# A change to a kernel

A Trainium2 kernel in raw Bass. Each change is traced through the code before it is run; then its result is given, and at the end why.

## The inputs

From the reference program:

~~~python
kernel_name = 'mk_lm_tower_d1_tok_ids2048_r4_551424'
~~~

The reference program's inputs, by name, type and shape:

~~~text
x: int32 [4, 512]
L0_tok_W: float32 [32000, 512]
L0_tok_delta_values: float32 [32768]
L0_tok_token_indices: int32 [64]
L0_attn_norm_w: float32 [512]
L0_attn_in_proj_w: float32 [6448, 512]
L0_attn_conv_w: float32 [3072, 4]
L0_attn_conv_b: float32 [3072]
L0_attn_dt_bias: float32 [48]
L0_attn_A_log: float32 [48]
L0_attn_D_param: float32 [48]
L0_attn_inner_norm_w: float32 [3072]
L0_attn_out_proj_w: float32 [512, 3072]
L0_attn_conv_state: float32 [1, 3072, 3]
L0_attn_ssm_state: float32 [1, 48, 128, 64]
L0_ffn_w1: float32 [2048, 512]
L0_ffn_g1: float32 [512]
L0_ffn_w2: float32 [2048, 512]
L0_ffn_g2: float32 [512]
L0_ffn_w3: float32 [512, 2048]
L0_ffn_g3: float32 [2048]
~~~

## The kernel

This version passes the check below. Parts that the changes do not touch are left out, as marked.

~~~python
from contextlib import ExitStack
import numpy as np
import concourse.bass as bass
from concourse import mybir
F32 = mybir.dt.float32
F32R = mybir.dt.float32r
BF16 = mybir.dt.bfloat16
I32 = mybir.dt.int32
ALU = mybir.AluOpType
ACT = mybir.ActivationFunctionType
AX = mybir.AxisListType
P = 128
VOCAB, DIM, TRAINED = 32000, 512, 64
BATCH, SEQ = 4, 512
TOKENS = BATCH * SEQ
TILES = TOKENS // P
KT = DIM // P
HEADS, HEAD, STATE, TAPS = 48, 64, 128, 4
INNER = HEADS * HEAD
GH = 4
GC = GH * HEAD
GROUPS = HEADS // GH
GT = GC // P
CHUNKS = SEQ // P
SLOTS = BATCH * CHUNKS
HIDDEN = 2048
HT = HIDDEN // P
EPS_NORM, EPS_RMS, EPS_BIT = 1e-5, 1e-5, 1e-8
MAGIC = 12582912.0
RSQRT_GUESS = 1597463007.0
WCOLS = 2048
def newton_rsqrt(eng, sem, count, y, v, t, steps=3):
# ... lines 33 to 44 left out
def embed(nc, d, k):
    with ExitStack() as ctx:
        def sb(name, shape, dt=F32):
            return ctx.enter_context(nc.sbuf_tensor(name, shape, dt))
        def sem(name):
            return ctx.enter_context(nc.semaphore(name))
# ... lines 51 to 75 left out
        loaded, ids_ready, chain = sem("em_loaded"), sem("em_ids"), sem("em_chain")
# ... lines 77 to 85 left out
        n_w = 3 * HIDDEN * DIM // P // WCOLS
# ... lines 87 to 89 left out
        def _(sp):
            sp.dma_start(id_col[:, :], d["id_col"]).then_inc(loaded, 16)
            sp.dma_start(tok[:, :], d["tok"]).then_inc(loaded, 16)
            sp.dma_start(id_row, d["id_row"].partition_broadcast(TRAINED)).then_inc(loaded, 16)
            sp.dma_start(delta[:, :], d["delta"]).then_inc(loaded, 16)
            sp.dma_start(norm_row[:, :], d["norm_w"].partition_broadcast(P)).then_inc(loaded, 16)
            sp.dma_start(k["ident"][:, :], d["ident"]).then_inc(loaded, 16)
            sp.dma_start(k["bcd_raw"][:, :, :], d["w_bcd"]).then_inc(bcd_loaded, 16)
            def chunk(n):
                if n >= 2:
                    sp.wait_ge(w_summed, n - 1)
                sp.dma_start(w_raw[:, n % 2, :], d["w_ffn"][n]).then_inc(w_loaded[n % 2], 16)
# ... lines 102 to 124 left out
        def _(act):
            act.wait_ge(bcd_loaded, 16)
            act.activation(k["bcd_hi"][:, :, :], k["bcd_raw"][:, :, :], ACT.Identity).then_inc(bcd_hi_done, 1)
            def sizes(n):
# ... lines 129 to 169 left out
        def _(dve):
# ... lines 171 to 180 left out
            dve.wait_ge(loaded, 6 * 16)
# ... lines 182 to 194 left out
            for t in range(TILES):
# ... lines 196 to 198 left out
                dve.tensor_tensor(h0[:, t, :], h0[:, t, :], p_delta[t % 4][:, :], ALU.add).then_inc(added, 1)
# ... lines 200 to 213 left out
            link(dve.tensor_scalar(ms[:, :], ms[:, :], EPS_RMS, None, ALU.add))
# ... lines 215 to 229 left out
def decays(nc, d, k):
    with ExitStack() as ctx:
        def sb(name, shape, dt=F32):
            return ctx.enter_context(nc.sbuf_tensor(name, shape, dt))
        def sem(name):
            return ctx.enter_context(nc.semaphore(name))
# ... lines 236 to 245 left out
        pick_last = sb("pick_last", [P, P])
        dt_bias = sb("dt_bias", [HEADS, 1])
# ... lines 248 to 254 stand in the diff
        p_cb = ctx.enter_context(nc.psum_tensor("p_cb", [P, 4, P], F32))
# ... lines 256 to 259 left out
        loaded, biases = sem("bd_loaded"), sem("bd_biases")
# ... lines 261 to 266 left out
        sizes, mean_done, ln_in, ln_done = sem("bd_sizes"), sem("bd_mean"), sem("bd_lnin"), sem("bd_ln")
        block = ctx.enter_context(nc.Block())
        @block.sync
        def _(sp):
            for to, of in ((dt_bias[:, :], d["dt_bias"]), (a_log[:, :], d["a_log"])):
                sp.dma_start(to, of).then_inc(biases, 16)
# ... lines 273 to 280 stand in the diff
            sp.wait_ge(hi_ready, 1)
# ... lines 282 to 289 left out
        def _(pe):
# ... lines 291 to 305 left out
            pe.wait_ge(sizes, 1)
            pe.matmul(p_cq[0][:, 0:3], ones, sum3[:, :], start=True, stop=True).then_inc(mean_done, 1)
# ... lines 308 to 337 left out
        def _(act):
# ... lines 339 to 349 left out
            act.activation(soft[:, :], soft[:, :], ACT.Exp, scale=-1.0).then_inc(steps_a, 1)
# ... lines 351 to 353 left out
            act.activation(k["ath"][:, :], den[:, :], ACT.Ln).then_inc(ln_done, 1)
# ... lines 355 to 369 left out
            act.wait_ge(diff_ready, 2)
# ... lines 371 to 377 stand in the diff
            dve.tensor_reduce(sum3[:, :], k["w_sum"][:, :].rearrange("p (w c) -> p w c", w=3), AX.X, ALU.add
                              ).then_inc(sizes, 1)
# ... lines 380 to 391 stand in the diff
            dve.tensor_scalar(k["ath"][:, :], k["ath"][:, :], 0.5 / 127.0, None, ALU.mult)
            dve.wait_ge(steps_a, 4)
            dve.scalar_tensor_tensor(out=soft[:, :], in0=dt_pre[:, :], scalar=0.0, in1=soft[:, :],
                                     op0=ALU.max, op1=ALU.add).then_inc(steps_v, 1)
# ... lines 396 to 398 left out
            def mask_cb(b):
                dve.wait_ge(cb_done, b + 1)
                dve.tensor_tensor(k["cb"][:, b * CHUNKS:(b + 1) * CHUNKS, :], p_cb[:, :, :],
                                  tri[:, :].unsqueeze(1).to_broadcast([P, CHUNKS, P]), ALU.mult
# ... lines 403 to 408 left out
            dve.tensor_tensor_scan(cum[:, :], dt_pre[:, :], soft[:, :], 0.0, ALU.mult, ALU.add).then_inc(cum_ready, 1)
# ... lines 410 to 427 left out
def mixer(nc, d, k):
    with ExitStack() as ctx:
        def sb(name, shape, dt=F32):
# ... lines 431 to 442 stand in the diff
        conv = sb("conv", [P, GT, SEQ])
        th_x = sb("th_x", [P, SEQ])
        z2 = sb("z2", [P, 2, GT, SEQ])
# ... lines 446 to 454 left out
        gate = sb("gate", [P, GT, P])
        g_hi = sb("g_hi", [P, 2, GT, P], F32R)
        g_lo = sb("g_lo", [P, 2, GT, P], F32R)
# ... lines 458 to 463 left out
        p_yt = bank("p_yt", [P, 512])
# ... lines 465 to 470 stand in the diff
        par_done = sem("par")
        tables_done = sem("tables")
        proj_done = sem("proj")
        raw_done, tap_done = sem("raw"), sem("tap")
# ... lines 475 to 483 left out
        def wait(eng, s, per_group, g, local, unit=1):
            v = count(per_group, g, local)
# ... lines 486 to 491 stand in the diff
            for s in range(-4, SLOTS):
                body(0, s)
            with eng.Fori(1, GROUPS - 1) as g:
                for s in range(SLOTS):
                    body(g, s)
            for s in range(SLOTS + 2):
                body(GROUPS - 1, s)
        def kind(s):
            return (s + 4) // 4, s % 4, s % 4 < GT
        def x_count(i, j):
            return GT * i + j + 1
        def state_count(i, q):
            return (CHUNKS - 1) * i + min(q + 1, CHUNKS - 1)
        block = ctx.enter_context(nc.Block())
# ... lines 506 to 513 stand in the diff
                gg = g + s // SLOTS
                heads = bass.ds(gg * GH, GH)
                sp.dma_start(k["rows"][0:2, s % 2, :].bitcast(F32).rearrange("r (h t) -> r h t", h=GH),
                             d["cum"][:, heads, at]).then_inc(rows_in[s % 2], 16)
                for part in range(2):
                    sp.dma_start(k["cols"][2 + part * GH:2 + (part + 1) * GH, s % 2, :].bitcast(F32),
# ... lines 520 to 543 stand in the diff
                for p, (w, x, before) in enumerate(passes):
                    if before is not None:
# ... lines 546 to 550 left out
            def body(g, s):
# ... lines 552 to 557 left out
                if exists(g, s + 4):
                    i, j, is_x = kind(s)
                    b = i % BATCH
                    if i % BATCH == 0:
                        wait(pe, w_lo_done, 6, g, (6 if i else 0) + j + 1)
                    if is_x:
                        wait(pe, z_done, 8, g, x_count(i - 1, j))
                    else:
                        wait(pe, raw_done, 8, g, x_count(i, j - GT))
                        wait(pe, tap_done, 8, g, x_count(i, j - GT))
# ... lines 568 to 572 left out
                if exists(g, s - 2):
                    wait(pe, acc_done, 16, g, s - 2)
                    y_hi, y_lo = ([y_part[:, s % 2, c, :] for c in range(GT)] for y_part in (g_hi, g_lo))
                    w_hi, w_lo = ([w[:, c, :] for c in range(GT)] for w in (wo_hi, wo_lo))
# ... lines 577 to 586 left out
                if exists(g, s):
                    wait(pe, y_done, 16, g, s)
                    if q == 0:
# ... lines 590 to 592 left out
                        wait(pe, xtok_done, 8, g, x_count(i, GT - 1))
# ... lines 594 to 596 left out
                    at = slice((s % SLOTS) * P, (s % SLOTS + 1) * P)
# ... lines 598 to 610 left out
                if q < CHUNKS - 1 and exists(g, s):
                    wait(pe, xdec_done, 12, g, state_count(i, q))
                    wait(pe, h_done, 12, g, state_count(i, q) - 1)
                    pe.matmul(p_s[:, 0:GC], k["b_tok"][:, s % SLOTS, :],
                              x_dec[:, :, :].rearrange("p h c -> p (h c)"), start=True, stop=True
                              ).then_inc(s_done, 1)
                if exists(g, s - 1):
                    wait(pe, y_done, 16, g, s)
                    wait(pe, gate_done, 16, g, s - 1)
                    for c in range(GT):
                        last = pe.transpose(p_yt[:, c * P:(c + 1) * P], y[:, (s - 1) % 2, c * P:(c + 1) * P],
                                            k["ident"][:, :])
                    last.then_inc(yt_done, 1)
            groups(pe, body)
# ... lines 625 to 631 stand in the diff
                    act.activation(wo_hi[:, n, :], stage[:, n % 2, :], ACT.Identity,
                                   scale=half[:, 6 * n + 5:6 * n + 6]).then_inc(w_hi_done, 1)
                else:
# ... lines 635 to 640 stand in the diff
                        weight_hi(-1, n)
                if exists(g, s + 1):
                    wait(act, d_done, 16, g, s + 2)
                    wait(act, y_mm, 16, g, s)
                    act.activation(m_t[:, (s + 1) % 2, :, :], p_d[:, :, :], ACT.Relu, scale=-1.0).then_inc(relu_done, 1)
                    wait(act, relu_done, 16, g, s + 2)
                    act.activation(m_t[:, (s + 1) % 2, :, :], m_t[:, (s + 1) % 2, :, :], ACT.Exp, scale=-1.0
# ... lines 648 to 652 left out
                if exists(g, s - 1):
# ... lines 654 to 656 left out
                    at = ((s - 1) % SLOTS) * GROUPS + gg
                    act.activation(sq[:, :], y[:, (s - 1) % 2, :], ACT.Square,
                                   accum_out=k["y_sq"][:, bass.ds(at, 1)]).then_inc(sq_done, 1)
                i, j, is_x = kind(s)
                if exists(g, s + 4):
                    wait(act, proj_done, 16, g, 4 * i + j + 1)
                    if is_x:
                        wait(act, conv_done, 24, g, 3 * x_count(i - 1, j))
                        act.activation(pad[:, j, TAPS - 1:], p_proj[j % 2][:, :], ACT.Identity).then_inc(raw_done, 1)
                        wait(act, par_done, 2, g, 2 * (i // BATCH) + 2)
                        wait(act, xt_done, 8, g, x_count(i - 1, j))
                        act.activation(conv[:, j, :], p_proj[j % 2][:, :], ACT.Identity,
                                       bias=half[:, 6 * j + 4:6 * j + 5], scale=half[:, 6 * j + 3:6 * j + 4]
                                       ).then_inc(tap_done, 1)
                    else:
                        wait(act, gate_done, 16, g, 4 * (i - 1))
                        act.activation(z2[:, i % 2, j - GT, :], p_proj[j % 2][:, :], ACT.Tanh, scale=0.5
                                       ).then_inc(zth_done, 1)
                if j in (1, 2) and exists(g, s + 3):
                    wait(act, conv_done, 24, g, 3 * x_count(i, j - 1))
                    wait(act, x_done, 8, g, x_count(i, j - 1) - 1)
                    act.activation(th_x[:, :], conv[:, j - 1, :], ACT.Tanh).then_inc(xth_done, 1)
# ... lines 679 to 682 left out
                if q >= 2 and exists(g, s + 4):
# ... lines 684 to 687 left out
                    wait(act, xdec_done, 12, g, 3 * i)
                    act.activation(x_tok[:, (i + 1) % 2, :, j * P:(j + 1) * P], p_xt[:, :, :], ACT.Identity
# ... lines 690 to 695 stand in the diff
            def weight_lo(g, n):
                wait(dve, w_hi_done, 6, g, 4 + n + 1)
                if n < 2:
                    dve.scalar_tensor_tensor(out=wo_lo[:, n, :], in0=stage[:, n % 2, :],
                                             scalar=half[:, 6 * n + 5:6 * n + 6], in1=wo_hi[:, n, :],
                                             op0=ALU.mult, op1=ALU.subtract).then_inc(w_lo_done, 1)
                else:
                    dve.tensor_tensor(wi_lo[:, n - 2, :, :].rearrange("p c m -> p (c m)"), stage[:, n % 2, :],
# ... lines 704 to 717 stand in the diff
                if s == -4:
                    parameters(0)
# ... lines 720 to 725 left out
                if exists(g, s - 2):
# ... lines 727 to 729 left out
                    wait(dve, z_done, 8, g, x_count(i, GT - 1))
                    dve.tensor_tensor(gate[:, :, :], p_yt[:, 0:GC].rearrange("p (c t) -> p c t", c=GT),
                                      z2[:, i % 2, :, q * P:(q + 1) * P], ALU.mult).then_inc(gate_done, 1)
                i, q = s // CHUNKS, s % CHUNKS
                if q < CHUNKS - 1 and exists(g, s):
                    wait(dve, xtok_done, 8, g, x_count(i, GT - 1))
                    wait(dve, s_done, 12, g, state_count(i, q) - 1)
                    dve.tensor_tensor(x_dec[:, :, :],
                                      x_tok[:, i % 2, q, :].rearrange("p (h c) -> p h c", h=GH),
                                      per_head(k["e_rest"], s % SLOTS, g), ALU.mult).then_inc(xdec_done, 1)
# ... lines 740 to 743 left out
                i, j, is_x = kind(s)
                if j in (2, 3) and exists(g, s + 2):
                    wait(dve, xth_done, 8, g, x_count(i, j - 2))
                    dve.scalar_tensor_tensor(out=conv[:, j - 2, :], in0=th_x[:, :], scalar=1.0,
                                             in1=conv[:, j - 2, :], op0=ALU.add, op1=ALU.mult).then_inc(x_done, 1)
                i, j, is_x = kind(s - 1)
                if s > -4 and exists(g, s + 3):
                    if is_x:
                        n = x_count(i, j)
                        wait(dve, raw_done, 8, g, n)
                        wait(dve, par_done, 2, g, 2 * (i // BATCH) + 2)
                        wait(dve, tap_done, 8, g, n)
                        for tap in range(TAPS - 1):
                            wait(dve, conv_done, 24, g, 3 * (n - 1) + tap)
                            dve.scalar_tensor_tensor(out=conv[:, j, :], in0=pad[:, j, tap:tap + SEQ],
                                                     scalar=half[:, 6 * j + tap:6 * j + tap + 1], in1=conv[:, j, :],
                                                     op0=ALU.mult, op1=ALU.add).then_inc(conv_done, 1)
                    else:
                        n = x_count(i, j - GT)
                        wait(dve, zth_done, 8, g, n)
                        dve.scalar_tensor_tensor(out=z2[:, i % 2, j - GT, :], in0=z2[:, i % 2, j - GT, :], scalar=1.0,
                                                 in1=p_proj[j % 2][:, :], op0=ALU.add, op1=ALU.mult
                                                 ).then_inc(z_done, 1)
                if exists(g, s + 1):
                    wait(dve, e_done, 16, g, s + 2)
                    dve.tensor_tensor(m_t[:, (s + 1) % 2, :, :], m_t[:, (s + 1) % 2, :, :],
                                      k["cb"][:, (s + 1) % SLOTS, :].unsqueeze(1).to_broadcast([P, GH, P]), ALU.mult
# ... lines 771 to 773 left out
                if exists(g, s):
                    t = s % SLOTS
# ... lines 776 to 780 left out
                    if q < CHUNKS - 1:
                        wait(dve, s_done, 12, g, state_count(i, q))
                        wait(dve, hdec_done, 12, g, state_count(i, q))
                        dve.tensor_tensor(h_next[:, :, :], h_dec[:, :, :],
                                          p_s[:, 0:GC].rearrange("p (h c) -> p h c", h=GH), ALU.add
                                          ).then_inc(h_done, 1)
                if exists(g, s - 2):
                    wait(dve, o_done, 16, g, s - 1)
                    t = (s - 2) % SLOTS
                    dve.tensor_tensor(k["acc"][:, t, :], k["acc"][:, t, :], p_o[:, :], ALU.add
                                      ).then_inc(acc_done, 1)
                if exists(g, s):
                    wait(dve, yx_done, 16, g, s + 1)
# ... lines 794 to 799 stand in the diff
                    wait(dve, tap_done, 8, g, 8)
# ... lines 801 to 804 left out
        def _(pool):
            def per_head(e):
                return e.unsqueeze(2).to_broadcast([P, GH, HEAD])
            def body(g, s):
                if not exists(g, s) or s < 0:
                    return
                i, q, t = s // CHUNKS, s % CHUNKS, s % SLOTS
# ... lines 812 to 818 stand in the diff
                    if q == 0:
# ... lines 820 to 830 left out
                pool.tensor_tensor(yv, yv, xd[:, :, :], ALU.add).then_inc(yx_done, 1)
            groups(pool, body)
def ffn(nc, d, k):
    with ExitStack() as ctx:
        def sb(name, shape, dt=F32):
            return ctx.enter_context(nc.sbuf_tensor(name, shape, dt))
        def sem(name):
            return ctx.enter_context(nc.semaphore("ff_" + name))
        h1 = k["acc"]
        n_w = 3 * HIDDEN * DIM // P // WCOLS
        per_w = n_w // 3
        NQ = HIDDEN // DIM
# ... lines 843 to 849 stand in the diff
        stats = sb("ff_stats", [P, TILES, 6])
# ... lines 851 to 874 left out
        p_h = [bank(f"p_h{i}", [P, HH, P], BF16) for i in range(2)]
# ... lines 876 to 883 stand in the diff
        hss_done, u3_ready = sem("hss"), sem("u3r")
# ... lines 885 to 889 left out
        def wait(eng, s, per_tile, t, local=0, unit=1):
            g, k_th = t
            value = (2 * per_tile * unit) * g + (per_tile * k_th + local) * unit
            if isinstance(value, int) and value <= 0:
                return
            eng.wait_ge(s, value)
        def tile(t, off):
            return t[0], t[1] + off
        def exists(t):
            return not isinstance(t[0], int) or 0 <= 2 * t[0] + t[1] < TILES
# ... lines 900 to 911 left out
        def _(sp):
            def residual(n):
# ... lines 914 to 933 stand in the diff
                    wait(sp, res_done, 1, u, 1)
                    sp.dma_start(d["out"][bass.ds(number(u) * P, P), :], res[:, u[1] % 2, :]
# ... lines 936 to 940 left out
        def _(pe):
# ... lines 942 to 948 left out
            def turn_hidden(t, half):
                wait(pe, q3_done, 1, t, 1)
                wait(pe, htc_done, 2, t, half - 1)
                for c in range(HH):
                    at = (half * HH + c) * P
                    last = pe.transpose(p_h[half][:, c, :], q3[:, at:at + P], k["ident_b"][:, :])
                last.then_inc(ht_done, 1)
            def up(t, n):
                wait(pe, qtc_done, 1, t, 1)
                wait(pe, h_done, NQ, t, n - 1)
                for w, p in ((0, p1), (1, p2)):
                    for c in range(KT):
                        at = c * HIDDEN + n * DIM
                        last = pe.matmul(p[n % 2][:, :], q_t[:, t[1] % 2, w * KT + c, :], tern[:, w, at:at + DIM],
                                         start=(c == 0), stop=(c == KT - 1))
                last.then_inc(w12_done, 1)
            def down(t):
                wait(pe, res_done, 1, t)
                for c in range(HT):
                    if c % HH == 0:
                        wait(pe, htc_done, 2, t, 1 + c // HH)
                    last = pe.matmul(p_o[:, :], q3_t[:, c, :], tern[:, 2, c * DIM:(c + 1) * DIM],
# ... lines 971 to 981 stand in the diff
                    if n < 2 and exists(back):
# ... lines 983 to 986 left out
                    down(back)
# ... lines 988 to 997 stand in the diff
                    wait(act, qt_done, 1, t)
                    act.activation(q12[:, w, :], u12[:, w, :], ACT.Copy, bias=-MAGIC).then_inc(q12_done, 1)
# ... lines 1000 to 1003 left out
            def copy_hidden(t, half):
                wait(act, ht_done, 2, t, half + 1)
# ... lines 1006 to 1020 stand in the diff
                    if exists(t):
                        wait(act, w12_done, NQ, t, n + 1)
                        wait(act, deq_done, 1, t, 1)
                        wait(act, h_done, NQ, t, n - 1)
                        act.activation(sw[:, n % 2, :], p1[n % 2][:, :], ACT.Silu,
                                       scale=deq12[:, t[1] % 2, 0:1]).then_inc(sw_done, 1)
# ... lines 1027 to 1036 left out
                if exists(u):
                    wait(act, u3_done, 1, u, 1)
                    wait(act, ht_done, 2, u)
# ... lines 1040 to 1048 stand in the diff
            pool.wait_ge(g3_loaded, 16)
            def body(t):
                if not exists(t):
                    return
                for n in range(NQ):
# ... lines 1054 to 1056 left out
                    pool.tensor_tensor(u3[:, t[1] % 2, at], h[:, t[1] % 2, at], g3[:, at], ALU.mult
# ... lines 1058 to 1060 left out
        def _(dve):
# ... lines 1062 to 1065 left out
                ins.then_inc(first, 1)
                dve.wait_ge(first, n_first)
# ... lines 1068 to 1078 stand in the diff
                                         in1=resid[:, t % AHEAD, :], op0=ALU.mult, op1=ALU.add).then_inc(h1_done, 1)
                if t:
                    dve.wait_ge(h1_done, t)
                    dve.bn_stats(stats[:, t - 1, :], h1[:, t - 1, :]).then_inc(first, 1)
                    n_first += 1
            dve.wait_ge(h1_done, TILES)
            link(dve.bn_stats(stats[:, TILES - 1, :], h1[:, TILES - 1, :]))
# ... lines 1086 to 1089 left out
            link(dve.tensor_scalar(v[:, :], mv[:, :, 1], EPS_NORM, None, ALU.add))
# ... lines 1091 to 1095 left out
            link(dve.tensor_scalar(ms[:, :], ms[:, :], EPS_BIT, None, ALU.add))
            n_first = newton_rsqrt(dve, first, n_first, rb[:, :], ms[:, :], tmp[:, :])
            link(dve.tensor_tensor(rn[:, :], rb[:, :], rstd[:, :], ALU.mult))
            dve.wait_ge(loaded, 2 * 16)
            def prepare(t, step):
                def after(n):
                    wait(dve, prep_step, PREP_STEPS, t, n)
                def col(a):
                    return a[:, bass.ds(number(t), 1)]
                if step < 2:
                    w = step
                    wait(dve, q12_done, 2, t)
                    dve.scalar_tensor_tensor(out=u12[:, w, :], in0=h1_of(t), scalar=col(minus_mean),
                                             in1=g12[:, w, :], op0=ALU.add, op1=ALU.mult).then_inc(prep_step, 1)
                elif step == 2:
# ... lines 1111 to 1113 left out
                elif step == 3:
# ... lines 1115 to 1122 left out
                elif step == 5:
                    dve.reciprocal(scale12[:, :], top12[:, :]).then_inc(prep_step, 1)
# ... lines 1125 to 1135 left out
            def hidden(t, step):
# ... lines 1137 to 1154 left out
                elif step < 13 and step % 3 == 2:
                    ins = dve.scalar_tensor_tensor(out=t3[:, :], in0=t3[:, :], scalar=-0.5, in1=ms3[:, :],
                                                   op0=ALU.mult, op1=ALU.mult)
                elif step < 13:
                    ins = dve.scalar_tensor_tensor(out=rb3[:, :], in0=t3[:, :], scalar=1.5, in1=rb3[:, :],
                                                   op0=ALU.add, op1=ALU.mult)
                elif step == 13:
                    ins = dve.tensor_scalar(top3[:, :], size3[:, :], rb3[:, 0:1], 1e-4, ALU.mult, ALU.max)
                elif step == 14:
                    ins = dve.reciprocal(scale3[:, :], top3[:, :])
                elif step == 15:
                    ins = dve.tensor_scalar(scale3[:, :], scale3[:, :], 127.0, rb3[:, 0:1], ALU.mult, ALU.mult)
                elif step == 16:
# ... lines 1168 to 1170 left out
                else:
                    dve.tensor_scalar(u3[:, t[1] % 2, :], u3[:, t[1] % 2, :], scale3[:, 0:1], MAGIC,
                                      ALU.mult, ALU.add).then_inc(u3_done, 1)
# ... lines 1174 to 1183 left out
            def result(t):
                wait(dve, o_done, 1, t, 1)
                wait(dve, deq3_done, 1, t, 1)
                g, k_th = t
                if not isinstance(g, int) or k_th >= 2:
                    dve.wait_ge(out_done[k_th % 2], 16 * g + 16 * (k_th // 2))
                dve.scalar_tensor_tensor(out=res[:, t[1] % 2, :], in0=p_o[:, :], scalar=deq3[:, t[1] % 2:t[1] % 2 + 1],
                                         in1=h1_of(t), op0=ALU.mult, op1=ALU.add).then_inc(res_done, 1)
# ... lines 1192 to 1201 stand in the diff
                    if exists(u):
                        for step in steps:
# ... lines 1204 to 1221 left out
                prepare_steps(5)
                hidden_steps(15)
# ... lines 1224 to 1236 stand in the diff
            return ctx.enter_context(nc.sbuf_tensor(name, shape, dt))
        TC = TILES * HEADS
# ... lines 1239 to 1245 stand in the diff
            "ident_b": sb("ident_b", [P, P], BF16),
        }
        with ExitStack() as inner:
            def sbi(name, shape, dt=F32):
                return inner.enter_context(nc.sbuf_tensor(name, shape, dt))
            k.update({
                "x_hi": sbi("x_hi", [P, KT, TOKENS], F32R),
                "x_lo": sbi("x_lo", [P, KT, TOKENS], F32R),
                "b_tok": sbi("b_tok", [P, TILES, P]),
                "c_t": sbi("c_t", [P, TOKENS]),
                "cb": sbi("cb", [P, TILES, P]),
                "e_cum": sbi("e_cum", [P, TC]),
# ... lines 1258 to 1264 stand in the diff
            with ExitStack() as early:
                for name, dt in (("bcd_raw", F32), ("bcd_hi", F32R), ("bcd_lo", F32R)):
# ... lines 1267 to 1271 left out
def layouts(x, L0_tok_W, L0_tok_delta_values, L0_tok_token_indices, L0_attn_norm_w, L0_attn_in_proj_w,
# ... lines 1273 to 1277 left out
    turned = c(w.T).reshape(KT, P, w.shape[0]).transpose(1, 0, 2)
    z, xc = turned[:, :, :INNER], turned[:, :, INNER:2 * INNER]
    w_in = np.stack([xc.reshape(P, KT, GROUPS, GT, P), z.reshape(P, KT, GROUPS, GT, P)], 3)
    w_in = w_in.transpose(2, 3, 4, 0, 1, 5).reshape(GROUPS, 2 * GT, P, KT * P)
# ... lines 1282 to 1284 left out
    per_channel = np.concatenate([np.asarray(L0_attn_conv_w), np.asarray(L0_attn_conv_b)[:, None],
# ... lines 1286 to 1292 stand in the diff
    rows = np.zeros((10, 2, GH, P), np.float32)
# ... lines 1294 to 1298 left out
    return {
        "id_col": c(np.asarray(x).reshape(TILES, P).T),
        "id_row": c(np.asarray(x).reshape(TOKENS)),
        "tok": c(np.asarray(L0_tok_token_indices).reshape(TRAINED, 1)),
        "delta": c(np.asarray(L0_tok_delta_values).reshape(DIM, TRAINED).T),
        "W": c(np.asarray(L0_tok_W)),
        "norm_w": c(np.asarray(L0_attn_norm_w)),
        "w_in": c(w_in), "w_bcd": c(w_bcd), "params": c(params),
        "w_out": c(np.asarray(L0_attn_out_proj_w).T).reshape(GROUPS, GT, P, DIM),
        "dt_bias": c(np.asarray(L0_attn_dt_bias).reshape(HEADS, 1)),
        "a_log": c(np.asarray(L0_attn_A_log).reshape(HEADS, 1)),
        "D": c(np.asarray(L0_attn_D_param)),
        "h_first": c(first),
        "w_ffn": c(np.concatenate([kmajor(L0_ffn_w1, KT), kmajor(L0_ffn_w2, KT), kmajor(L0_ffn_w3, HT)], 0)),
        "g12": c(np.stack([np.asarray(L0_ffn_g1), np.asarray(L0_ffn_g2)])),
        "g3": c(np.asarray(L0_ffn_g3)),
# ... lines 1315 to 1319 left out
        "rows": rows.reshape(10, 2, GH * P), "cols": cols,
# ... lines 1321 to 1334 left out
~~~

## The check

Each version is built for the chip and then run in the instruction-level simulator with its race detector on. The run must end, and the outputs must be finite and agree with the reference within bounds. A version can fail by a data race, a semaphore race, a deadlock, NaN or inf, wrong values, a read of memory that it has not written, or a refusal by the build. The simulator fills memory that was never written with NaN and refuses most reads of bytes that still belong to an earlier tile.

## Change 1, to the kernel above

~~~diff
--- before.py
+++ after.py
@@ -248,7 +248,7 @@
         a_log = sb("a_log", [HEADS, 1])
         neg_a = sb("neg_a", [HEADS, 1])
         ones = k["c_t"][:, 0:P]
-        sum3, s3, den = (sb(n, [P, 3]) for n in ("sum3", "s3", "den"))
+        sum3, s3, inv3, den = (sb(n, [P, 3]) for n in ("sum3", "s3", "inv3", "den"))
         rows_f = soft[0:10, 0:2 * GH * P].rearrange("r (n c) -> r n c", n=2)
         cols_f = soft[0:10, 2 * GH * P:2 * GH * P + 2 * P].rearrange("r (n c) -> r n c", n=2)
         p_proj = [ctx.enter_context(nc.psum_tensor(f"p_bcd{i}", [P, SEQ], F32)) for i in range(2)]
@@ -273,8 +273,7 @@
             for to, of in ((ones, d["ones"]), (tri[:, :], d["tri"]),
                            (pick_last[:, :], d["pick_last"]),
                            (rows_f, d["rows"]), (cols_f, d["cols"]),
-                           (k["d_row"][:, :], d["D"].partition_broadcast(P)),
-                           (k["params"][:, :, :], d["params"])):
+                           (k["d_row"][:, :], d["D"].partition_broadcast(P))):
                 sp.dma_start(to, of).then_inc(loaded, 16)
             sp.wait_ge(steps_v, 1)
             sp.dma_start(dt_pre[:, :], d["keep"].partition_broadcast(HEADS)).then_inc(keep_in, 16)
@@ -371,7 +370,7 @@
             act.activation(k["e_rest"][:, :], k["e_rest"][:, :], ACT.Exp)
         @block.vector
         def _(dve):
-            dve.wait_ge(loaded, 7 * 16)
+            dve.wait_ge(loaded, 6 * 16)
             dve.tensor_copy(k["ident_b"][:, :], k["ident"][:, :]).then_inc(consts, 1)
             dve.tensor_copy(k["rows"][:, :, :], rows_f).then_inc(consts, 1)
             dve.tensor_copy(k["cols"][:, :, :], cols_f).then_inc(consts, 1)
@@ -380,12 +379,14 @@
             dve.wait_ge(mean_done, 1)
             dve.tensor_scalar(s3[:, :], p_cq[0][:, 0:3], 1.0 / (HIDDEN * DIM), None, ALU.mult).then_inc(sizes, 1)
             dve.wait_ge(sizes, 2)
-            dve.tensor_scalar(k["inv3"][:, :], s3[:, :], EPS_BIT, None, ALU.add).then_inc(sizes, 1)
+            dve.tensor_scalar(inv3[:, :], s3[:, :], EPS_BIT, None, ALU.add).then_inc(sizes, 1)
             dve.tensor_scalar(den[:, :], s3[:, :], -1.0, 1.0, ALU.mult, ALU.add).then_inc(sizes, 1)
             dve.wait_ge(sizes, 4)
-            dve.reciprocal(k["inv3"][:, :], k["inv3"][:, :])
+            dve.reciprocal(inv3[:, :], inv3[:, :]).then_inc(sizes, 1)
             dve.reciprocal(den[:, :], den[:, :]).then_inc(sizes, 1)
-            dve.wait_ge(sizes, 5)
+            dve.wait_ge(sizes, 6)
+            dve.tensor_copy(k["inv_all"][:, :].rearrange("p (w c) -> p w c", w=3),
+                            inv3[:, :].unsqueeze(2).to_broadcast([P, 3, GROUPS // 3]))
             dve.scalar_tensor_tensor(out=den[:, :], in0=s3[:, :], scalar=1.0, in1=den[:, :],
                                      op0=ALU.add, op1=ALU.mult).then_inc(ln_in, 1)
             dve.wait_ge(ln_done, 1)
@@ -431,12 +432,16 @@
             return ctx.enter_context(nc.sbuf_tensor(name, shape, dt))
         def sem(name):
             return ctx.enter_context(nc.semaphore("mx_" + name))
+        PIECE = WCOLS // 4
         stage = sb("stage", [P, 2, DIM])
         wi_hi = sb("wi_hi", [P, 2 * GT, KT, P], F32R)
         wi_lo = sb("wi_lo", [P, 2 * GT, KT, P], F32R)
         wo_hi = sb("wo_hi", [P, GT, DIM], F32R)
         wo_lo = sb("wo_lo", [P, GT, DIM], F32R)
         half = sb("half", [P, 12])
+        params = sb("params", [P, 18])
+        inv_now = sb("inv_now", [P, 1])
+        piece = sb("piece", [P, PIECE], BF16)
         d_now = sb("d_now", [P, GH])
         all_now = sb("all_now", [P, TILES, GH])
         pad = sb("pad", [P, GT, TAPS - 1 + SEQ])
@@ -465,6 +470,8 @@
         p_xt = bank("p_xt", [P, CHUNKS, P])
         p_o = bank("p_o", [P, DIM])
         raw_in = [sem(f"raw_in{i}") for i in range(2)]
+        par_in = sem("par_in")
+        tanh_done, piece_done, piece_stored = sem("tanh"), sem("piece"), sem("pstored")
         rows_in = [sem(f"rows_in{i}") for i in range(2)]
         h_in = sem("h_in")
         w_hi_done, w_lo_done = sem("w_hi"), sem("w_lo")
@@ -486,6 +493,7 @@
             if isinstance(v, int) and v <= 0:
                 return
             eng.wait_ge(s, v * unit)
+        PIECE_SLOTS = (4, 7, 13, 15)
         def exists(g, slot):
             return not isinstance(g, int) or 0 <= g * SLOTS + slot < GROUPS * SLOTS
         def groups(eng, body):
@@ -506,8 +514,27 @@
         @block.sync
         def _(sp):
             def load_weights(g, n, src):
-                wait(sp, w_lo_done, 6, g, 4 + n - 2 + 1)
+                if n < 2:
+                    wait(sp, piece_done, 4, g, 0)
+                    wait(sp, w_lo_done, 6, g, 4)
+                elif n < 4:
+                    wait(sp, piece_done, 4, g, n - 1)
+                else:
+                    wait(sp, w_lo_done, 6, g, 4 + n - 1)
                 sp.dma_start(stage[:, n % 2, :], src).then_inc(raw_in[n % 2], 16)
+            def load_piece(g, i):
+                if i >= 2 and not exists(g, SLOTS):
+                    wait(sp, piece_done, 4, g, i - 1)
+                else:
+                    wait(sp, w_lo_done, 6, g, 4 + i + 1 + (2 if i >= 2 else 0))
+                sp.dma_start(stage[:, i % 2, 0:PIECE], d["w_ffn"][g, :, i * PIECE:(i + 1) * PIECE]
+                             ).then_inc(raw_in[i % 2], 16)
+            def store_piece(g, i):
+                wait(sp, piece_done, 4, g, i + 1)
+                sp.dma_start(d["tern"][g, :, i * PIECE // 2:(i + 1) * PIECE // 2], piece[:, :].bitcast(F32)).then_inc(piece_stored, 16)
+            def load_params(g):
+                wait(sp, par_done, 2, g, 0)
+                sp.dma_start(params[:, :], d["params"][g]).then_inc(par_in, 16)
             def load_rows(g, s):
                 wait(sp, d_done, 16, g, s - 1)
                 at = slice((s % SLOTS) * P, (s % SLOTS + 1) * P)
@@ -520,24 +547,45 @@
                                  d["cum"][part, heads, at]).then_inc(rows_in[s % 2], 16)
             def body(g, s):
                 if s == -4:
+                    load_params(0)
                     for n in range(2, 6):
-                        load_weights(-1, n, d["w_in"][0, n - 2])
+                        if n >= 4:
+                            wait(sp, w_lo_done, 6, 0, n - 3)
+                        sp.dma_start(stage[:, n % 2, :], d["w_in"][0, n - 2]).then_inc(raw_in[n % 2], 16)
                     sp.dma_start(h_first[:, :, :], d["h_first"][0]).then_inc(h_in, 16)
                     for n in range(2):
                         load_rows(0, n)
+                if s == 5:
+                    store_piece(g, 0)
+                if s == 8:
+                    store_piece(g, 1)
+                if s == 14:
+                    store_piece(g, 2)
+                if s == 1 and not (isinstance(g, int) and g == 0):
+                    store_piece(g - 1, 3)
+                if s == SLOTS + 1:
+                    store_piece(g, 3)
                 if s == 0:
                     for n in range(2):
                         load_weights(g, n, d["w_out"][g, n])
                 if 0 <= s and exists(g, s + 2):
                     load_rows(g, s + 2)
-                if s in (4, 5, 8, 9) and exists(g, SLOTS):
-                    j = (4, 5, 8, 9).index(s)
+                if s in (2, 3):
+                    load_piece(g, s - 2)
+                if s == 12:
+                    for i in (2, 3):
+                        load_piece(g, i)
+                if s in (6, 8, 9, 10) and exists(g, SLOTS):
+                    j = (6, 8, 9, 10).index(s)
                     load_weights(g, j + 2, d["w_in"][g + 1, j])
+                if s == 4 and exists(g, SLOTS):
+                    load_params(g + 1)
                 if s == 14 and exists(g, SLOTS):
                     wait(sp, y_mm, 16, g, 13)
                     wait(sp, hdec_done, 12, g, 10)
                     sp.dma_start(h_first[:, :, :], d["h_first"][g + 1]).then_inc(h_in, 16)
             groups(sp, body)
+            sp.wait_ge(piece_stored, 16 * 4 * GROUPS)
         @block.tensor
         def _(pe):
             def split_products(out, *passes):
@@ -625,7 +673,7 @@
         @block.scalar
         def _(act):
             def weight_hi(g, n):
-                wait(act, raw_in[n % 2], 3, g, (4 + n) // 2 + 1, 16)
+                wait(act, raw_in[n % 2], 5, g, 2 + (n // 2 + 1 if n < 2 else n // 2 + 2), 16)
                 if n < 2:
                     wait(act, o_done, 16, g, 0)
                     wait(act, par_done, 2, g, 2)
@@ -635,6 +683,12 @@
                     wait(act, proj_done, 16, g, 12 + n - 2 + 1)
                     act.activation(wi_hi[:, n - 2, :, :].rearrange("p c m -> p (c m)"), stage[:, n % 2, :],
                                    ACT.Identity).then_inc(w_hi_done, 1)
+            def piece_tanh(g, i):
+                k_th = (2, 2, 5, 5)[i] if exists(g, SLOTS) or i < 2 else 3
+                wait(act, raw_in[i % 2], 5, g, 2 + k_th, 16)
+                wait(act, tables_done, 3, g, 3)
+                act.activation(stage[:, i % 2, 0:PIECE], stage[:, i % 2, 0:PIECE], ACT.Tanh, scale=inv_now[:, 0:1]
+                               ).then_inc(tanh_done, 1)
             def body(g, s):
                 if s == -4:
                     for n in range(2, 6):
@@ -690,6 +744,8 @@
                                    ).then_inc(xtok_done, 1)
                 if 8 <= s < 12 and exists(g, SLOTS):
                     weight_hi(g, s - 6)
+                if s in PIECE_SLOTS:
+                    piece_tanh(g, PIECE_SLOTS.index(s))
             groups(act, body)
         @block.vector
         def _(dve):
@@ -704,14 +760,20 @@
                                       wi_hi[:, n - 2, :, :].rearrange("p c m -> p (c m)"), ALU.subtract
                                       ).then_inc(w_lo_done, 1)
             def parameters(g):
-                dve.tensor_scalar(half[:, :], k["params"][:, bass.ds(g, 1), 0:12], 0.5, None, ALU.mult
-                                  ).then_inc(par_done, 1)
-                dve.tensor_copy(pad[:, :, 0:TAPS - 1], k["params"][:, bass.ds(g, 1), 12:18]
-                                .rearrange("p g (j t) -> p (g j) t", j=GT)).then_inc(par_done, 1)
+                wait(dve, par_in, 1, g, 1, 16)
+                dve.tensor_scalar(half[:, :], params[:, 0:12], 0.5, None, ALU.mult).then_inc(par_done, 1)
+                dve.tensor_copy(pad[:, :, 0:TAPS - 1], params[:, 12:18].rearrange("p (j t) -> p j t", j=GT)
+                                ).then_inc(par_done, 1)
             def tables(g):
                 dve.tensor_copy(d_now[:, :], k["d_row"][:, bass.ds(g * GH, GH)]).then_inc(tables_done, 1)
                 dve.tensor_copy(all_now[:, :, :], k["e_all"][:, :].rearrange("p (t h) -> p t h", h=HEADS)
                                 [:, :, bass.ds(g * GH, GH)]).then_inc(tables_done, 1)
+                dve.tensor_copy(inv_now[:, :], k["inv_all"][:, bass.ds(g, 1)]).then_inc(tables_done, 1)
+            def round_piece(g, i):
+                wait(dve, tanh_done, 4, g, i + 1)
+                wait(dve, piece_stored, 4, g, i, 16)
+                dve.tensor_scalar(piece[:, :], stage[:, i % 2, 0:PIECE], MAGIC, -MAGIC, ALU.add, ALU.add
+                                  ).then_inc(piece_done, 1)
             def per_head(e, t, g):
                 return e[:, bass.ds(g * GH + t * HEADS, GH)].unsqueeze(2).to_broadcast([P, GH, HEAD])
             def body(g, s):
@@ -794,6 +856,8 @@
                     dve.tensor_tensor(yv, yv, p_y[:, 0, :, :], ALU.add).then_inc(y_done, 1)
                 if 8 <= s < 12 and exists(g, SLOTS):
                     weight_lo(g, s - 6)
+                if s in PIECE_SLOTS:
+                    round_piece(g, PIECE_SLOTS.index(s))
                 if s == 15 and exists(g, SLOTS):
                     tables(g + 1)
                 if s == 10 and exists(g, SLOTS):
@@ -812,7 +876,7 @@
                 wait(pool, xtok_done, 8, g, x_count(i, GT - 1))
                 wait(pool, yx_done, 16, g, s)
                 if s == 0:
-                    wait(pool, tables_done, 2, g, 2)
+                    wait(pool, tables_done, 3, g, 3)
                 pool.tensor_tensor(xd[:, :, :], x_tok[:, i % 2, q, :].rearrange("p (h c) -> p h c", h=GH),
                                    per_head(d_now[:, :]), ALU.mult).then_inc(xd_done, 1)
                 if q < CHUNKS - 1:
@@ -843,7 +907,6 @@
         HH = HT // 2
         tern = sb("tern", [P, 3, KT * HIDDEN], BF16)
         AHEAD = 4
-        raw = sb("ff_raw", [P, AHEAD, WCOLS])
         resid = sb("ff_resid", [P, AHEAD, DIM])
         g12 = sb("g12", [P, 2, DIM])
         g3 = sb("g3", [P, HIDDEN])
@@ -876,8 +939,7 @@
         p_o = bank("p_out", [P, DIM])
         loaded, g3_loaded, first = sem("loaded"), sem("g3_loaded"), sem("first")
         resid_in = [sem(f"resid{i}") for i in range(AHEAD)]
-        raw_in = [sem(f"raw{i}") for i in range(AHEAD)]
-        h1_done, tanh_done, tern_done = sem("h1"), sem("tanh"), sem("tern")
+        h1_done, up_in, down_in = sem("h1"), sem("up_in"), sem("down_in")
         prep_step, u12_done, deq_done = sem("prep_step"), sem("u12"), sem("deq")
         q12_done, qt_done, qtc_done = sem("q12"), sem("qt"), sem("qtc")
         w12_done, sw_done, h_done = sem("w12"), sem("sw"), sem("h")
@@ -914,20 +976,18 @@
                 if n >= AHEAD:
                     sp.wait_ge(h1_done, n - AHEAD + 1)
                 sp.dma_start(resid[:, n % AHEAD, :], d["resid"][n]).then_inc(resid_in[n % AHEAD], 16)
-            def chunk(n):
-                if n >= AHEAD:
-                    sp.wait_ge(tern_done, n - AHEAD + 1)
-                sp.dma_start(raw[:, n % AHEAD, :], d["w_ffn"][n]).then_inc(raw_in[n % AHEAD], 16)
             for n in range(TILES):
                 residual(n)
-                if n >= TILES - AHEAD:
-                    chunk(n - (TILES - AHEAD))
-            for n in range(2):
-                sp.dma_start(g12[:, n, :], d["g12"][n].partition_broadcast(P)).then_inc(loaded, 16)
-            for n in range(AHEAD, n_w):
-                chunk(n)
-                if n == 2 * per_w - 1:
-                    sp.dma_start(g3[:, :], d["g3"].partition_broadcast(P)).then_inc(g3_loaded, 16)
+                if n % 2:
+                    i = n // 2
+                    sp.dma_start(tern[:, i // per_w, (i % per_w) * WCOLS:(i % per_w + 1) * WCOLS].bitcast(F32), d["tern"][i]
+                                 ).then_inc(up_in, 16)
+                if n == 1:
+                    for w in range(2):
+                        sp.dma_start(g12[:, w, :], d["g12"][w].partition_broadcast(P)).then_inc(loaded, 16)
+            sp.dma_start(g3[:, :], d["g3"].partition_broadcast(P)).then_inc(g3_loaded, 16)
+            for i in range(per_w):
+                sp.dma_start(tern[:, 2, i * WCOLS:(i + 1) * WCOLS].bitcast(F32), d["tern"][2 * per_w + i]).then_inc(down_in, 16)
             def body(t):
                 u = tile(t, -3)
                 if exists(u):
@@ -971,11 +1031,11 @@
                                      start=(c == 0), stop=(c == HT - 1))
                 last.then_inc(o_done, 1)
             turn_inputs((0, 0))
-            pe.wait_ge(tern_done, 2 * per_w)
+            pe.wait_ge(up_in, 16 * 2 * per_w)
             def body(t):
                 back = tile(t, -2)
                 if isinstance(t[0], int) and t[1] == 2:
-                    pe.wait_ge(tern_done, n_w)
+                    pe.wait_ge(down_in, 16 * per_w)
                 for n in range(NQ):
                     if exists(t):
                         up(t, n)
@@ -988,10 +1048,6 @@
             slots(pe, body)
         @block.scalar
         def _(act):
-            def squashed(i):
-                act.wait_ge(raw_in[i % AHEAD], 16 * (i // AHEAD + 1))
-                act.activation(raw[:, i % AHEAD, :], raw[:, i % AHEAD, :], ACT.Tanh,
-                               scale=k["inv3"][:, i // per_w:i // per_w + 1]).then_inc(tanh_done, 1)
             def quantised_inputs(t):
                 for w in range(2):
                     wait(act, u12_done, 2, t, w + 1)
@@ -1006,15 +1062,9 @@
                 wait(act, o_done, 1, t)
                 act.activation(q3_t[:, half * HH:(half + 1) * HH, :], p_h[half][:, :, :], ACT.Copy
                                ).then_inc(htc_done, 1)
-            for i in range(2):
-                squashed(i)
             quantised_inputs((0, 0))
             copy_inputs((0, 0))
-            for i in range(2, 4):
-                squashed(i)
             quantised_inputs((0, 1))
-            for i in range(4, 2 * per_w):
-                squashed(i)
             def body(t):
                 back = tile(t, -2)
                 for n in range(NQ):
@@ -1040,9 +1090,6 @@
                     act.activation(q3[:, :], u3[:, u[1] % 2, :], ACT.Copy, bias=-MAGIC).then_inc(q3_done, 1)
                 if exists(tile(t, 2)):
                     quantised_inputs(tile(t, 2))
-                if isinstance(t[0], int) and t[1] < 2:
-                    for i in range(2):
-                        squashed(2 * per_w + 2 * t[1] + i)
             slots(act, body)
         @block.gpsimd
         def _(pool):
@@ -1068,11 +1115,6 @@
             link(dve.tensor_reduce(v[:, :], k["y_sq"][:, :].rearrange("p (t g) -> p t g", g=GROUPS), AX.X, ALU.add))
             link(dve.tensor_scalar(v[:, :], v[:, :], 1.0 / INNER, EPS_RMS, ALU.mult, ALU.add))
             n_first = newton_rsqrt(dve, first, n_first, r[:, :], v[:, :], tmp[:, :])
-            def ternary(i):
-                w = i // per_w
-                dve.wait_ge(tanh_done, i + 1)
-                dve.tensor_scalar(tern[:, w, (i % per_w) * WCOLS:(i % per_w + 1) * WCOLS], raw[:, i % AHEAD, :],
-                                  MAGIC, -MAGIC, ALU.add, ALU.add).then_inc(tern_done, 1)
             for t in range(TILES):
                 dve.wait_ge(resid_in[t % AHEAD], 16 * (t // AHEAD + 1))
                 dve.scalar_tensor_tensor(out=h1[:, t, :], in0=h1[:, t, :], scalar=r[:, t:t + 1],
@@ -1192,10 +1234,6 @@
             for t in range(2):
                 for step in range(9):
                     prepare((0, t), step)
-                for i in range(2 * t, 2 * t + 2):
-                    ternary(i)
-            for i in range(4, 2 * per_w):
-                ternary(i)
             def body(t):
                 u, ahead = tile(t, -1), tile(t, 2)
                 def hidden_steps(*steps):
@@ -1224,13 +1262,11 @@
                 prepare_steps(6)
                 hidden_steps(16, 17)
                 prepare_steps(7, 8)
-                if isinstance(t[0], int) and t[1] < 2:
-                    for i in range(2):
-                        ternary(2 * per_w + 2 * t[1] + i)
             slots(dve, body)
 def build(nc, d):
     d = dict(d)
     d["resid"] = nc.dram_tensor("resid_scratch", [TILES, P, DIM], F32, kind="Internal").ap()
+    d["tern"] = nc.dram_tensor("tern_scratch", [GROUPS, P, WCOLS // 2], F32, kind="Internal").ap()
     d["cum"] = nc.dram_tensor("cum_scratch", [2, HEADS, TOKENS], F32, kind="Internal").ap()
     with ExitStack() as ctx:
         def sb(name, shape, dt=F32):
@@ -1239,7 +1275,7 @@
         k = {
             "acc": sb("acc", [P, TILES, DIM]),
             "w_sum": sb("w_sum", [P, 12]),
-            "inv3": sb("inv3", [P, 3]),
+            "inv_all": sb("inv_all", [P, GROUPS]),
             "ath": sb("ath", [P, 3]),
             "y_sq": sb("y_sq", [P, TILES * GROUPS]),
             "ident": sb("ident_f", [P, P]),
@@ -1258,7 +1294,6 @@
                 "e_all": sbi("e_all", [P, TC]),
                 "e_rest": sbi("e_rest", [P, TC]),
                 "d_row": sbi("d_row", [P, HEADS]),
-                "params": sbi("params", [P, GROUPS, 18]),
                 "rows": sbi("rows", [10, 2, GH * P], F32R),
                 "cols": sbi("cols", [10, 2, P], F32R),
             })
@@ -1286,7 +1321,7 @@
                                   np.asarray(L0_attn_inner_norm_w)[:, None]], 1)
     params = np.concatenate([per_channel.reshape(GROUPS, GT, P, 6).transpose(2, 0, 1, 3).reshape(P, GROUPS, 12),
                              np.asarray(L0_attn_conv_state)[0].reshape(GROUPS, GT, P, 3).transpose(2, 0, 1, 3)
-                             .reshape(P, GROUPS, 6)], 2)
+                             .reshape(P, GROUPS, 6)], 2).transpose(1, 0, 2)
     kmajor = lambda a, n: c(np.asarray(a).T).reshape(n, P, -1).transpose(1, 0, 2).reshape(P, -1, WCOLS).transpose(1, 0, 2)
     first = np.asarray(L0_attn_ssm_state)[0].reshape(GROUPS, GH, STATE, HEAD).transpose(0, 2, 1, 3)
     i = np.arange(P)
~~~

### Trace

1. Hunks in order, constants first: GROUPS = 48/4 = 12, SLOTS = 16, GT = 2, PIECE = 512, `n_w` = 12, `per_w` = 4.
 - decays: new local `inv3`; the `params` load goes; `loaded` target 7*16 to 6*16; `sizes` gains one increment; a copy fills `k["inv_all"]`.
 - mixer buffers: `params`, `inv_now`, `piece`, and semaphores `par_in`, `tanh_done`, `piece_done`, `piece_stored`.
 - SP: `load_weights` waits rewritten; piece loads, piece stores and parameter loads added; first weight loads written out by hand; final wait on `piece_stored`.
 - Scalar: `weight_hi` wait on `raw_in` changed from 3 per group to 5; `piece_tanh` added.
 - Vector: `parameters` reads the new tile; `tables` makes 3 increments; `round_piece` added. Pool's `tables_done` unit becomes 3.
 - ffn: raw chunks, `squashed` and `ternary` go; `tern` is loaded from DRAM with `up_in` and `down_in`.
 - build and layouts: DRAM `tern`, `inv_all` [P, 12], `params` transposed to group first.

2. decays. The loop now has six loads (ones, tri, pick_last, rows, cols, d_row), which matches 6*16. `sizes`: reduce 1, s3 2, inv3 and den 4, both reciprocals 6. `wait_ge(sizes, 6)` precedes the copy, so the in-place reciprocal has completed. The copy has view [P, 3, 4] on both sides. Its reader is in the mixer, a later Block. This closes.

3. Stage loads per parity, in SP order. Before group 0: n = 2, 4 on `raw_in[0]` and n = 3, 5 on `raw_in[1]`, two each. In group g: `w_out` at s = 0 (one each), pieces 0 and 1 at s = 2, 3 (one each), `w_in` n = 2..5 at s = 6, 8, 9, 10 (two each), pieces 2 and 3 at s = 12 (one each). That is five each, with base 2 + 5g.

4. Does the Scalar side ask for those numbers in ordinary groups? `5, g, 2 + (n // 2 + 1 if n < 2 else n // 2 + 2)`: n = 0, 1 give 5g+3; pieces 0, 1 give 5g+4; n = 2, 3 give 5g+5; n = 4, 5 give 5g+6; pieces 2, 3 give 5g+7. With g = 5: 28, 29, 30, 31, 32, and the next group's `w_out` asks 33. The last group has no `w_in` loads, and `k_th` = 3 gives 5*11+5 = 60, the right third load. These targets are exact.

5. What does the same formula ask at the start? At s == -4 the Scalar body runs `weight_hi(-1, n)` for n = 2..5. The definition of `count` is left out, but its use is a linear one: the old 3 per group with local (4+n)//2+1 gave -3+4 = 1 for n = 2 and -3+5 = 2 for n = 4, exactly the first two loads. The new numbers are -5+2+3 = 0 for n = 2 and n = 3, and -5+2+4 = 1 for n = 4 and n = 5. The needed values are 1, 1, 2, 2. The formula treats pieces 2 and 3 as following the weights of the previous group, but group -1 has no pieces.

6. Is the zero target caught by another wait? `wait` has `if isinstance(v, int) and v <= 0: return`, so n = 2 and n = 3 issue no wait at all. The only other wait in that branch is `wait(act, proj_done, 16, g, 12 + n - 2 + 1)`, which is -16+12+n-1 = n-5, at most 0 for every n in 2..5, also skipped. The ACTIVATE reading `stage[:, 0, :]` therefore starts with nothing between it and `sp.dma_start(stage[:, n % 2, :], d["w_in"][0, n - 2])` in the same Block. The Trainium skill's DMA page says data has landed only once the full semaphore increment has arrived, with a fixed cost of about 2 µs. Scalar and SP have separate streams, so nothing else orders them.

7. Consequences further on. `weight_lo(-1, 2)` waits only `w_hi_done` >= 1, which that early ACTIVATE supplies, so Vector also reads `stage` unordered with the load. Its `w_lo_done` then releases load n = 4 into the same slot, possibly with load n = 2 still in flight; both increment `raw_in[0]`, and the n = 4 ACTIVATE waits for only 16. That is a semaphore race as well, but it sits behind the unordered read. Old bytes would also give wrong weights.

8. Remaining stage reuse. Piece 0 loads after `w_lo_done` 6g+5 and piece 1 after 6g+6, the last readers of `w_out`. n = 2 loads after `piece_done` 4g+1, n = 3 after 4g+2, n = 4 after `w_lo_done` 6g+7, piece 2 after 6g+9 (n = 4 read) and piece 3 after 6g+10. The next `w_out` waits `piece_done` 4(g+1). No overlap in steady groups.

9. `piece` is a single buffer. `round_piece` waits `piece_stored` for 4g+i stores; stores are issued at s = 5, 8, 14 and the next s = 1, each after the rounding at 4, 7, 13 and 15. The last store is at s = 17 of group 11. The totals are 48 stores and `16 * 4 * GROUPS`. The bf16 [P, 512] viewed as F32 is [P, 256], equal to the DRAM slice. This closes, with no cycle.

10. `tables(g + 1)` rewrites `inv_now` at s = 15 after `round_piece` 3, which waited `tanh_done` 4g+4; closed. `load_params(g + 1)` waits 2(g+1) of `par_done`, both readers of the old tile. In ffn, `up_in` gets 8 loads (odd n up to 15), matching `16 * 2 * per_w`, and `down_in` gets 4.

11. Weighing. The missing waits of step 6 are met at the mixer's first slot on every schedule: a Scalar read and a DMA write of the same `stage` bytes with no order. The semaphore trouble and wrong numbers come behind it. The whole space total cannot be formed. The forecast is a data race on `stage`.

Verdict before the run: it fails with a data race (chance of passing: 4 in 100).

### Result

The version read memory that it had not written, or went out of bounds.

~~~text
RuntimeError: Attempt to read data for sbuf tensor stage (id: 67) accessed memory that's potentially conflicting with
  - bcd_raw (line 1302, 
~~~

## Trying a fix

Steps 5 to 7 found this fault. With group -1 the targets on `raw_in` are 0, 0, 1, 1 instead of 1, 1, 2, 2, so the first ACTIVATE reads `stage` (id 67) before its load lands. The bytes still belong to `bcd_raw`; the message is cut after "line 1302,".

~~~diff
--- before.py
+++ after.py
@@ -674,5 +674,8 @@
         def _(act):
             def weight_hi(g, n):
-                wait(act, raw_in[n % 2], 5, g, 2 + (n // 2 + 1 if n < 2 else n // 2 + 2), 16)
+                if isinstance(g, int) and g < 0:
+                    act.wait_ge(raw_in[n % 2], 16 * (n // 2))
+                else:
+                    wait(act, raw_in[n % 2], 5, g, 2 + (n // 2 + 1 if n < 2 else n // 2 + 2), 16)
                 if n < 2:
                     wait(act, o_done, 16, g, 0)
~~~

The four initial conversions now wait for 16, 16, 32 and 32, exactly their own loads, and `w_lo_done` then frees each half in order. Later groups keep 5g+3 to 5g+7, which match the loads. No buffer or increment is added. The remaining risk is a second fault hidden by the early stop, in the piece handshakes, in the left-out lines or in the feed-forward loads; the printed counts show none. Chance of passing: 83 in 100.

The patched version passed the check.

The run confirms the wait added for group -1; the patched version was not run on a chip. The patch cures the fault: each of the four initial ACTIVATEs that read `stage` now follows its own load, no more order is added than needed, and no part of the change is given up. The printed lines show no other place to mend. That the message's reader is this ACTIVATE is likely, since the printed part names no instruction.

## Why change 1 failed

A read must be ordered after the load it depends on, for example by a wait that counts that load, and in the simulator bytes that the new tensor has not yet received may still belong to an earlier one. The ownership rule comes from the check's description. Before the change, the old formula came out at exactly the loads made before group 0. On a chip the engines run unsynchronised, so old bytes could be taken as weights.

The trace in hindsight. Step 5 and step 6 reached the cause. Step 11 went wrong in naming the result: "The forecast is a data race on `stage`". It asked only what orders the read against the load, and not what the bytes held at that moment. This is the first use of `stage`; apart from the load that the read should have waited for, nothing printed in the mixer writes those bytes before it. The check's description says the simulator refuses most reads of bytes that still belong to an earlier tile, and `bcd_raw` stands under `with ExitStack() as early:`, which likely frees it before the mixer, so this early read meets that refusal. The unordered pair is real too, but the refusal was what the run reported. Step 7's early release of load n = 4 follows from the same zero, and the failing run did not report it. The patched version does not have it: the ACTIVATE for n = 2 waits for 16, so load n = 2 has landed before `w_lo_done` can release n = 4, whose reader waits for 32.

To carry over. When a per-group increment count changes, evaluate the wait formula at the prologue group as well: a target of 0 removes the wait there, and any target below the needed count lets the read start early. If the unguarded read is the buffer's first use and runs before its load, expect the read of unwritten or foreign bytes before the race.
